# A change to a kernel

A Trainium2 kernel in raw Bass. Each change is traced through the code before it is run; then its result is given, and at the end why.

## The inputs

From the reference program:

~~~python
kernel_name = 'mk_sandwich_d1_jaxref_r4_0cc7bb'
_drawn_inputs = setup_inputs
def setup_inputs(seed: int=0):
    np.random.seed(seed)
    _w = jnp.asarray
    def _L0_attn_setup():
        import jax, jax.numpy as jnp
        import numpy as np
        K_FACTOR = 0.5
        key = jax.random.key(seed)
        k1, k2, k3, k4 = jax.random.split(key, 4)
        B, S, H, I = (1, 512, 1024, 2752)
        x = jax.random.normal(k1, (B, S, H), dtype=jnp.float32)
        w_gate = jax.random.normal(k2, (I, H), dtype=jnp.float32) * 0.02
        w_up = jax.random.normal(k3, (I, H), dtype=jnp.float32) * 0.02
        w_down = jax.random.normal(k4, (H, I), dtype=jnp.float32) * 0.02
        return {'x': x, 'w_gate': w_gate, 'w_up': w_up, 'w_down': w_down}
    _L0_attn_in = _L0_attn_setup()
    def _L0_ffn_setup():
        import jax, jax.numpy as jnp
        import numpy as np
        DIM = 1024
        HID = 2752
        R = 16
        SCALING = 32.0 / 16.0
        def _lora_linear(x, w, a, b):
            base = jnp.einsum('bsd,od->bso', x, w)
            low = jnp.einsum('bsr,or->bso', jnp.einsum('bsd,rd->bsr', x, a), b)
            return base + low * SCALING
        key = jax.random.key(seed)
        ks = jax.random.split(key, 10)
        s_in = 1.0 / np.sqrt(DIM)
        s_hid = 1.0 / np.sqrt(HID)
        return {'x': jax.random.normal(ks[0], (4, 512, DIM), jnp.float32), 'w1': jax.random.normal(ks[1], (HID, DIM), jnp.float32) * s_in, 'w3': jax.random.normal(ks[2], (HID, DIM), jnp.float32) * s_in, 'w2': jax.random.normal(ks[3], (DIM, HID), jnp.float32) * s_hid, 'lora_A1': jax.random.normal(ks[4], (R, DIM), jnp.float32) * s_in, 'lora_B1': jax.random.normal(ks[5], (HID, R), jnp.float32) * 0.02, 'lora_A3': jax.random.normal(ks[6], (R, DIM), jnp.float32) * s_in, 'lora_B3': jax.random.normal(ks[7], (HID, R), jnp.float32) * 0.02, 'lora_A2': jax.random.normal(ks[8], (R, HID), jnp.float32) * s_hid, 'lora_B2': jax.random.normal(ks[9], (DIM, R), jnp.float32) * 0.02}
    _L0_ffn_in = _L0_ffn_setup()
    _d = {'L0_attn_x': _L0_attn_in['x'], 'L0_attn_w_gate': _L0_attn_in['w_gate'], 'L0_attn_w_up': _L0_attn_in['w_up'], 'L0_attn_w_down': _L0_attn_in['w_down'], 'L0_ffn_w1': _L0_ffn_in['w1'], 'L0_ffn_w3': _L0_ffn_in['w3'], 'L0_ffn_w2': _L0_ffn_in['w2'], 'L0_ffn_lora_A1': _L0_ffn_in['lora_A1'], 'L0_ffn_lora_B1': _L0_ffn_in['lora_B1'], 'L0_ffn_lora_A3': _L0_ffn_in['lora_A3'], 'L0_ffn_lora_B3': _L0_ffn_in['lora_B3'], 'L0_ffn_lora_A2': _L0_ffn_in['lora_A2'], 'L0_ffn_lora_B2': _L0_ffn_in['lora_B2']}
    _x0 = _d['L0_attn_x']
    _d['L0_attn_x'] = jax.random.normal(jax.random.fold_in(jax.random.key(seed), 1), (4, 512, 1024), dtype=_x0.dtype)
    del _x0
    return _d
def setup_inputs(seed=0):
    import zlib
    import numpy as np
    out = dict(_drawn_inputs(seed))
    spreads = {}
    factors = {}
    for name, (base, spread) in spreads.items():
        noise = np.random.default_rng([zlib.crc32(name.encode()), seed]).standard_normal(out[name].shape)
        drawn = base * np.exp(spread * noise) if base else spread * noise
        out[name] = jnp.asarray(drawn.astype(out[name].dtype))
    for name, factor in factors.items():
        out[name] = (out[name] * factor).astype(out[name].dtype)
    return out
~~~

## The kernel

This version passes the check below. Parts that the changes do not touch are left out, as marked.

~~~python
from contextlib import ExitStack
import concourse.bass as bass
from concourse import mybir
from concourse.alu_op_type import AluOpType as ALU
F32 = mybir.dt.float32
F32R = mybir.dt.float32r
U32 = mybir.dt.uint32
U8 = mybir.dt.uint8
ACT = mybir.ActivationFunctionType
AX_X = mybir.AxisListType.X
P = 128
TOKENS = 2048
H = 1024
I = 2752
R = 16
KB = H // P
NC = -(-I // P)
NP = NC // 2
NG = 4
TG = TOKENS // NG
TT = TG // P
K_ZERO = I // 2
EPS = 1e-5
LORA_SCALE = 2.0
WT = H
WX = H + P
JG = NC
JU = NC + 2 * NP
JB = 1 + 2 * NC + 2 * NP + 1
JC = JG + JU + JB
def need(eng, sem, value):
    if isinstance(value, int) and value <= 0:
        return
    eng.wait_ge(sem, value)
def jobs_g(g):
    return 0 if isinstance(g, int) and g == 0 else g * JC - JB
def jobs_u(g):
    return g * JC + JG
def jobs_b(g, last):
    return g * JC + 2 * JG + JU - (JG if last else 0)
def prods_g(g):
    return 0 if isinstance(g, int) and g == 0 else g * (4 * NC + 1) - 2 * NC - 1
def prods_u(g):
    return g * (4 * NC + 1) + NC
def prods_b(g, last):
    return g * (4 * NC + 1) + (2 if last else 3) * NC
def blocks_u(g):
    return g * (16 * NP + KB) + 0
def blocks_b(g):
    return g * (16 * NP + KB) + 8 * NP
def chunks_u(g):
    return g * 2 * NC
def chunks_b(g):
    return g * 2 * NC + NC
def ffn_sandwich(nc, x, w_gate, w_up, w_down, w1, w3, w2, lora_a13, lora_b2, out):
    ctx = ExitStack()
    with ctx:
        def sb(name, shape, dt):
            return ctx.enter_context(nc.sbuf_tensor(name, shape, dt))
        def bank(name):
            return ctx.enter_context(nc.psum_tensor(name, [P, 512], F32))
        def sem(name):
            return ctx.enter_context(nc.semaphore(name))
        x_mid = nc.dram_tensor("x_mid", (TOKENS // P, P, H), F32, kind="Internal").ap()
        mag = sb("mag", [P, TT, NC * P], F32)
        sign = sb("sign", [P, NC, TG], U8)
        xa_hi = sb("xa_hi", [P, KB, TG], F32R)
        xa_lo = sb("xa_lo", [P, KB, TG], F32R)
        xb_hi = sb("xb_hi", [P, KB, TG], F32R)
        xb_lo = sb("xb_lo", [P, KB, TG], F32R)
        acc = sb("acc", [P, KB, TG], F32)
        h_hi = sb("h_hi", [P, 2, 2, TG], F32R)
        h_lo = sb("h_lo", [P, 2, 2, TG], F32R)
        raw = [sb(f"raw{i}", [P, WX], F32) for i in range(2)]
        w_hi = [sb(f"w_hi{i}", [P, WX], F32R) for i in range(2)]
        w_lo = [sb(f"w_lo{i}", [P, WX], F32R) for i in range(2)]
        hf = sb("hf", [P, 2, TG], F32)
        sm = sb("sm", [P, TG], F32)
        act_s = sb("act_s", [P, 2, TG], F32)
        row_y = sb("row_y", [P, H], F32)
        row_x = sb("row_x", [P, H], F32)
        lora_in = sb("lora_in", [P, TG], F32R)
        lora_mid = sb("lora_mid", [P, TG], F32R)
        ident = sb("ident", [P, P], F32)
        stats = sb("stats", [P, 2, 6], F32)
        mv = sb("mv", [P, 2], F32)
        ra = sb("ra", [P, 1], F32)
        rb = sb("rb", [P, 1], F32)
        rc = sb("rc", [P, 1], F32)
        cand = sb("cand", [P, TT], U32)
        kth = sb("kth", [P, TT], U32)
        bit = sb("bit", [P, TT], U32)
        below = sb("below", [P, TT], U32)
        cnt = sb("cnt", [P, TT], F32)
        quota = sb("quota", [P, TT], F32)
        bank_a = [bank("bank_a0"), bank("bank_a1")]
        bank_c = [bank("bank_c0"), bank("bank_c1")]
        bank_d = [bank("bank_d0"), bank("bank_d1")]
        bank_t = bank("bank_t")
        bank_l = bank("bank_l")
        ident_ok = sem("ident_ok")
        lora_clear = sem("lora_clear")
        raw_in = [sem("raw_in0"), sem("raw_in1")]
        hi_done = sem("hi_done")
        lo_done = sem("lo_done")
        job_done = sem("job_done")
        gate_silu = sem("gate_silu")
        gate_sign = sem("gate_sign")
        gate_tr = sem("gate_tr")
        mag_done = sem("mag_done")
        masked = sem("masked")
        mask_tr = sem("mask_tr")
        sm_done = sem("sm_done")
        ffn_silu = sem("ffn_silu")
        h_done = sem("h_done")
        h_hi_done = sem("h_hi_done")
        h_lo_done = sem("h_lo_done")
        block_done = sem("block_done")
        acc_done = sem("acc_done")
        low_hi = sem("low_hi")
        low_lo = sem("low_lo")
        y_tr = sem("y_tr")
        y_copied = sem("y_copied")
        row_in = sem("row_in")
        mid_ready = sem("mid_ready")
        mid_out = sem("mid_out")
        out_ready = sem("out_ready")
        out_done = sem("out_done")
        xn_done = sem("xn_done")
        xn_tr = sem("xn_tr")
        xt_hi = sem("xt_hi")
        xt_lo = sem("xt_lo")
        x_t = x.rearrange("(n p) h -> n p h", p=P)
        out_t = out.rearrange("(n p) h -> n p h", p=P)
        def row_loads_p(g):
            return 0 if isinstance(g, int) and g == 0 else TT * (3 * g - 1)
        def row_loads_fa(g):
            return TT * (3 * g + 1)
        def row_loads_fb(g, last):
            return TT * (3 * g + 3) - (TT if last else 0)
        block = ctx.enter_context(nc.Block())
        @block.sync
        def _(sp):
            def tile(j, r, src, n):
                need(sp, lo_done, j - 1)
                sp.dma_start(raw[r][:, 0:n], src).then_inc(raw_in[r], 16)
            def phase_g(g):
                jb = jobs_g(g)
                for r in range(2):
                    tile(jb + r, r, w_gate[r], WT)
                with sp.Fori(1, NP) as q:
                    for r in range(2):
                        tile(jb + 2 * q + r, r, w_gate[2 * q + r], WT)
            def phase_u(g):
                jb = jobs_u(g)
                for r in range(2):
                    tile(jb + r, r, w_up[r], WT)
                with sp.Fori(1, NP) as p:
                    for r in range(2):
                        tile(jb + 4 * p - 2 + r, r, w_up[2 * p + r], WT)
                    for r in range(2):
                        tile(jb + 4 * p + r, r, w_down[2 * p - 2 + r], WT)
                for r in range(2):
                    tile(jb + JU - 2 + r, r, w_down[2 * NP - 2 + r], WT)
            def phase_b(g, last):
                jb = jobs_b(g, last)
                tile(jb, 0, lora_a13, WX)
                for c in range(2):
                    tile(jb + 1 + 2 * c, 1, w1[c], WX)
                    tile(jb + 2 + 2 * c, 0, w3[c], WX)
                with sp.Fori(1, NP) as p:
                    for c in range(2):
                        tile(jb + 6 * p - 1 + 2 * c, 1, w1[2 * p + c], WX)
                        tile(jb + 6 * p + 2 * c, 0, w3[2 * p + c], WX)
                    for j in range(2):
                        tile(jb + 6 * p + 3 + j, 1 - j, w2[2 * p - 2 + j], WX)
                for j in range(2):
                    tile(jb + JB - 3 + j, 1 - j, w2[2 * NP - 2 + j], WX)
                tile(jb + JB - 1, 1, lora_b2, WX)
            phase_g(0)
            phase_u(0)
            with sp.Fori(1, NG) as g:
                phase_g(g)
                phase_b(g - 1, False)
# ... lines 185 to 187 left out
        def _(pe):
            def split_product(dst, r, at, hi, lo, first, last):
                wh, wl = w_hi[r][:, at:at + P], w_lo[r][:, at:at + P]
                nc.tensor.matmul(dst, wh, hi, start=first, stop=False)
                nc.tensor.matmul(dst, wh, lo, start=False, stop=False)
                return nc.tensor.matmul(dst, wl, hi, start=False, stop=last)
            def job_in(dst, j, r, xh, xl, lora=False):
                pe.wait_ge(lo_done, j + 1)
                for k in range(KB):
                    ins = split_product(dst, r, k * P, xh[:, k, :], xl[:, k, :], k == 0,
                                        k == KB - 1 and not lora)
                if lora:
                    nc.tensor.matmul(dst, w_hi[r][:, H:WX], lora_in[:, :], start=False, stop=False)
                    ins = nc.tensor.matmul(dst, w_lo[r][:, H:WX], lora_in[:, :], start=False, stop=True)
                ins.then_inc(job_done, 1)
            def gate_transposes(n, r):
                pe.wait_ge(gate_silu, n + 1)
                need(pe, mag_done, n)
                for t in range(TT):
                    ins = nc.tensor.transpose(bank_t[:, t * P:(t + 1) * P],
                                              act_s[:, r, t * P:(t + 1) * P], ident[:, :])
                ins.then_inc(gate_tr, 1)
            def phase_g(g):
                jb = jobs_g(g)
                n0 = g * NC
                def chunk(c, r, first):
                    if not first:
                        pe.wait_ge(gate_silu, n0 + c - 1)
                    job_in(bank_a[r][:, :], jb + c, r, xa_hi, xa_lo)
                pe.wait_ge(xt_lo, 2 * (2 * TT * g + TT))
                chunk(0, 0, True)
                chunk(1, 1, True)
                gate_transposes(n0, 0)
                with pe.Fori(1, NP) as q:
                    chunk(2 * q, 0, False)
                    gate_transposes(n0 + 2 * q - 1, 1)
                    chunk(2 * q + 1, 1, False)
                    gate_transposes(n0 + 2 * q, 0)
                gate_transposes(n0 + NC - 1, 1)
            def down_job(blocks, j, r, half, slot, p_first, y_before, lora=None):
                pe.wait_ge(lo_done, j + 1)
                if lora is not None:
                    split_product(bank_l[:, :], r, H, h_hi[:, slot, half, :], h_lo[:, slot, half, :], *lora)
                for b in range(4):
                    if p_first and half == 0 and b < 2:
                        need(pe, y_copied, y_before)
                    else:
                        pe.wait_ge(acc_done, blocks + 4 * half + b - 1)
# ... lines 236 to 239 left out
            def phase_u(g):
                jb, c0, bb = jobs_u(g), g * NC, blocks_u(g)
                hb = chunks_u(g)
                def ups(p, j, first):
                    for r in range(2):
                        c = 2 * p + r
                        pe.wait_ge(masked, c0 + c + 1)
                        need(pe, sm_done, c0 + c)
                        for t in range(TT):
                            ins = nc.tensor.transpose(bank_t[:, t * P:(t + 1) * P],
                                                      act_s[:, r, t * P:(t + 1) * P], ident[:, :])
                        ins.then_inc(mask_tr, 1)
                        if not first:
                            pe.wait_ge(h_done, hb + c - 1)
                        job_in(bank_a[r][:, :], j + r, r, xa_hi, xa_lo)
                def downs(p, j, slot, p_first):
                    pe.wait_ge(h_lo_done, hb + 2 * p + 2)
                    for half in range(2):
                        down_job(bb + 8 * p, j + half, half, half, slot, p_first, 4 * TT * g)
                pe.wait_ge(gate_silu, (g + 1) * NC)
                if not (isinstance(g, int) and g == 0):
                    pe.wait_ge(ffn_silu, g * NC)
                ups(0, jb, True)
                ups(1, jb + 2, False)
                downs(0, jb + 4, 0, True)
                with pe.Fori(1, NP // 2) as m:
                    for s in range(2):
                        p = 2 * m + s
                        ups(p, jb + 4 * p - 2, False)
                        downs(p - 1, jb + 4 * p, 1 - s, False)
                ups(NP - 1, jb + 4 * NP - 6, False)
                downs(NP - 2, jb + 4 * NP - 4, 1, False)
                downs(NP - 1, jb + 4 * NP - 2, 0, False)
            def y_transposes(n, blocks):
                pe.wait_ge(acc_done, blocks)
                for t in range(TT):
                    for half in range(2):
                        need(pe, y_copied, 2 * (n + t))
                        for b in range(4):
                            ins = nc.tensor.transpose(bank_d[half][:, b * P:(b + 1) * P],
# ... lines 280 to 282 left out
            def xn_transposes(n, t):
                pe.wait_ge(xn_done, n + t + 1)
                need(pe, xt_lo, 2 * (n + t))
                for half in range(2):
                    for b in range(4):
                        k = 4 * half + b
                        ins = nc.tensor.transpose(bank_a[half][:, b * P:(b + 1) * P],
                                                  row_y[:, k * P:(k + 1) * P], ident[:, :])
                    ins.then_inc(xn_tr, 1)
            def prepare_a(g):
                for t in range(TT):
                    xn_transposes(2 * TT * g, t)
            def finish_a(g):
                for t in y_transposes(2 * TT * g, blocks_u(g) + 8 * NP):
                    xn_transposes(2 * TT * g + TT, t)
            def finish_b(g):
                for _ in y_transposes(2 * TT * g + TT, blocks_b(g) + 8 * NP + KB):
                    pass
            def phase_b(g, last):
                jb, bb, hb = jobs_b(g, last), blocks_b(g), chunks_b(g)
                n0 = g * NC
                pe.wait_ge(xt_lo, 2 * (2 * TT * g + 2 * TT))
                pe.wait_ge(gate_silu, (g + 1 if last else g + 2) * NC)
                pe.wait_ge(lo_done, jb + 1)
                need(pe, low_lo, 2 * g)
                for k in range(KB):
                    ins = split_product(bank_l[:, :], 0, k * P, xb_hi[:, k, :], xb_lo[:, k, :],
                                        k == 0, k == KB - 1)
                ins.then_inc(job_done, 1)
                def pairs(p, j, first):
                    for c in range(2):
                        if not first:
                            pe.wait_ge(ffn_silu, n0 + 2 * p + c - 1)
                        job_in(bank_a[c][:, :], j + 2 * c, 1, xb_hi, xb_lo, True)
                        if not first:
                            pe.wait_ge(h_done, hb + 2 * p + c - 1)
                        job_in(bank_c[c][:, :], j + 2 * c + 1, 0, xb_hi, xb_lo, True)
                def downs(p, j, slot, p_first, p_last=False):
                    pe.wait_ge(h_lo_done, hb + 2 * p + 2)
                    for half in range(2):
                        down_job(bb + 8 * p, j + half, 1 - half, half, slot, p_first,
                                 4 * TT * g + 2 * TT, (p_first and half == 0, p_last and half == 1))
                pe.wait_ge(low_lo, 2 * g + 1)
                pairs(0, jb + 1, True)
                pairs(1, jb + 5, False)
                downs(0, jb + 9, 0, True)
                with pe.Fori(1, NP // 2) as m:
                    for s in range(2):
                        p = 2 * m + s
                        pairs(p, jb + 6 * p - 1, False)
                        downs(p - 1, jb + 6 * p + 3, 1 - s, False)
                pairs(NP - 1, jb + 6 * NP - 7, False)
                downs(NP - 2, jb + 6 * NP - 3, 1, False)
                downs(NP - 1, jb + JB - 3, 0, False, True)
                pe.wait_ge(low_lo, 2 * g + 2)
                pe.wait_ge(lo_done, jb + JB)
                for b in range(KB):
                    pe.wait_ge(acc_done, bb + 8 * NP + b - 1)
                    nc.tensor.matmul(bank_d[b % 2][:, :], w_hi[1][:, b * P:(b + 1) * P], lora_mid[:, :],
                                     start=True, stop=False)
                    ins = nc.tensor.matmul(bank_d[b % 2][:, :], w_lo[1][:, b * P:(b + 1) * P],
                                           lora_mid[:, :], start=False, stop=True)
                    ins.then_inc(block_done, 1)
# ... lines 346 to 360 left out
        def _(act):
# ... lines 362 to 368 left out
            def phase_g(g, width):
                jb, n0, pb = jobs_g(g), g * NC, prods_g(g)
                def chunk(c, r, n, first):
                    w_high(jb + c + 2, r, n, job_done, pb + c + 1)
                    if first:
                        need(act, h_done, g * 2 * NC - NC if not isinstance(g, int) else 0)
                    else:
                        act.wait_ge(gate_tr, n0 + c - 1)
                        act.wait_ge(gate_sign, n0 + c - 1)
                    nc.scalar.activation(act_s[:, r, :], bank_a[r][:, :], ACT.Silu).then_inc(gate_silu, 1)
                def magnitude(c):
                    act.wait_ge(gate_tr, n0 + c + 1)
                    nc.scalar.activation(mag[:, :, bass.ds(c * P, P)],
                                         bank_t[:, :].rearrange("p (t i) -> p t i", t=TT),
                                         ACT.Abs).then_inc(mag_done, 1)
                chunk(0, 0, WT, True)
                chunk(1, 1, WT, True)
                magnitude(0)
                with act.Fori(1, NP - 1) as q:
                    chunk(2 * q, 0, WT, False)
                    magnitude(2 * q - 1)
                    chunk(2 * q + 1, 1, WT, False)
                    magnitude(2 * q)
                chunk(NC - 2, 0, width, False)
                magnitude(NC - 3)
                chunk(NC - 1, 1, width, False)
                magnitude(NC - 2)
                magnitude(NC - 1)
            def phase_u(g):
                jb, pb, bb, hb = jobs_u(g), prods_u(g), blocks_u(g), chunks_u(g)
                def ups(p, j, slot):
                    for r in range(2):
                        w_high(j + r + 2, r, WT, job_done, pb + 2 * p + r + 1)
                        h_high(hb + 2 * p + r, slot, r)
                def downs(p, j, n):
                    for half in range(2):
                        w_high(j + half + 2, half, n, block_done, bb + 8 * p + 4 * half + 4)
                ups(0, jb, 0)
                ups(1, jb + 2, 1)
                downs(0, jb + 4, WT)
                with act.Fori(1, NP // 2) as m:
                    for s in range(2):
                        p = 2 * m + s
                        ups(p, jb + 4 * p - 2, s)
                        downs(p - 1, jb + 4 * p, WT)
                ups(NP - 1, jb + 4 * NP - 6, 0)
                downs(NP - 2, jb + 4 * NP - 4, WT)
                downs(NP - 1, jb + 4 * NP - 2, WX)
            def phase_b(g, last):
                jb, pb, bb, hb = jobs_b(g, last), prods_b(g, last), blocks_b(g), chunks_b(g)
                n0 = g * NC
                w_high(jb + 2, 0, WX, job_done, pb + 1)
                nc.scalar.activation(lora_in[:, :], bank_l[:, :], ACT.Copy, scale=LORA_SCALE).then_inc(low_hi, 1)
                def pairs(p, j, slot, first):
                    for c in range(2):
                        k = 2 * p + c
                        w_high(j + 2 * c + 2, 1, WX, job_done, pb + 2 * k + 2)
                        if first:
                            act.wait_ge(gate_sign, (g + 1 if last else g + 2) * NC)
                        else:
                            act.wait_ge(h_done, hb + k - 1)
                        nc.scalar.activation(act_s[:, c, :], bank_a[c][:, :], ACT.Silu).then_inc(ffn_silu, 1)
                        w_high(j + 2 * c + 3, 0, WX, job_done, pb + 2 * k + 3)
                        h_high(hb + k, slot, c)
                def downs(p, j, n):
                    for half in range(2):
                        w_high(j + half + 2, 1 - half, WX, block_done, bb + 8 * p + 4 * half + 4)
                pairs(0, jb + 1, 0, True)
                pairs(1, jb + 5, 1, False)
                downs(0, jb + 9, WX)
                with act.Fori(1, NP // 2) as m:
                    for s in range(2):
                        p = 2 * m + s
                        pairs(p, jb + 6 * p - 1, s, False)
                        downs(p - 1, jb + 6 * p + 3, WX)
                pairs(NP - 1, jb + 6 * NP - 7, 0, False)
                downs(NP - 2, jb + 6 * NP - 3, WX)
                w_high(jb + JB - 1, 1, WX, block_done, bb + 8 * NP - 4)
                if not last:
                    w_high(jb + JB, 0, WT, block_done, bb + 8 * NP)
                act.wait_ge(block_done, bb + 8 * NP)
                nc.scalar.activation(lora_mid[:, :], bank_l[:, :], ACT.Copy, scale=LORA_SCALE).then_inc(low_hi, 1)
                if not last:
                    w_high(jb + JB + 1, 1, WT, block_done, bb + 8 * NP + KB)
            def x_high(dst, n, t):
                for half in range(2):
# ... lines 455 to 458 left out
            def y_copy(n, t):
                for half in range(2):
                    act.wait_ge(y_tr, 2 * (n + t) + half + 1)
                    nc.scalar.activation(row_y[:, half * 512:half * 512 + 512], bank_d[half][:, :],
                                         ACT.Copy).then_inc(y_copied, 1)
            def prepare_a(g):
                n = 2 * TT * g
                for t in range(TT):
                    need(act, xn_done, n + t)
                    if t == 0:
                        need(act, mid_out, 16 * TT * g)
                    act.dma_start(row_x[:, :], x_t[TT * g + t]).then_inc(row_in, 16)
                    x_high(xa_hi, n, t)
            def finish_a(g):
                n = 2 * TT * g + TT
                for t in range(TT):
                    act.wait_ge(xn_done, n + t)
                    need(act, mid_out, 16 * (TT * g + t))
                    if t == 0:
                        need(act, out_done, 16 * TT * g)
                    act.dma_start(row_x[:, :], x_t[TT * g + t]).then_inc(row_in, 16)
                    act.wait_ge(xn_tr, 2 * (n + t))
                    y_copy(2 * TT * g, t)
                    act.wait_ge(mid_ready, TT * g + t + 1)
                    act.dma_start(x_mid[TT * g + t], row_x[:, :]).then_inc(mid_out, 16)
                    x_high(xb_hi, n, t)
            def finish_b(g, last):
                for t in range(TT):
                    if t == 0:
                        before = 2 * TT * (g + 1) + (0 if last else TT)
                        act.wait_ge(xn_done, before)
                        act.wait_ge(xn_tr, 2 * before)
                        act.wait_ge(mid_out, 16 * TT * (g + 1))
                    need(act, out_done, 16 * (TT * g + t))
                    act.dma_start(row_x[:, :], x_mid[TT * g + t]).then_inc(row_in, 16)
                    need(act, out_ready, TT * g + t)
                    y_copy(2 * TT * g + TT, t)
                    act.wait_ge(out_ready, TT * g + t + 1)
                    act.dma_start(out_t[TT * g + t], row_x[:, :]).then_inc(out_done, 16)
            act.wait_ge(lora_clear, 2)
            for r in range(2):
# ... lines 500 to 503 left out
            finish_a(0)
            with act.Fori(1, NG) as g:
                prepare_a(g)
                phase_g(g, WX)
# ... lines 508 to 512 left out
            finish_b(NG - 1, True)
            act.wait_ge(out_done, 16 * TT * NG)
            act.wait_ge(mid_out, 16 * TT * NG)
        @block.gpsimd
        def _(pool):
            def w_low(j, r, n):
                pool.wait_ge(hi_done, j + 1)
                nc.gpsimd.tensor_tensor(w_lo[r][:, 0:n], raw[r][:, 0:n], w_hi[r][:, 0:n],
                                        ALU.subtract).then_inc(lo_done, 1)
            def h_low(n, slot, r):
                pool.wait_ge(h_hi_done, n + 1)
                nc.gpsimd.tensor_tensor(h_lo[:, slot, r, :], hf[:, r, :], h_hi[:, slot, r, :],
                                        ALU.subtract).then_inc(h_lo_done, 1)
            def phase_g(g, width):
                jb = jobs_g(g)
                with pool.Fori(0, NP - 1) as q:
                    for r in range(2):
                        w_low(jb + 2 * q + r + 2, r, WT)
                for r in range(2):
                    w_low(jb + NC + r, r, width)
            def phase_u(g):
                jb, hb = jobs_u(g), chunks_u(g)
                def ups(p, j, slot):
                    for r in range(2):
                        w_low(j + r + 2, r, WT)
                        h_low(hb + 2 * p + r, slot, r)
                def downs(j, n):
                    for half in range(2):
                        w_low(j + half + 2, half, n)
                ups(0, jb, 0)
                ups(1, jb + 2, 1)
                downs(jb + 4, WT)
                with pool.Fori(1, NP // 2) as m:
                    for s in range(2):
                        p = 2 * m + s
                        ups(p, jb + 4 * p - 2, s)
                        downs(jb + 4 * p, WT)
                ups(NP - 1, jb + 4 * NP - 6, 0)
                downs(jb + 4 * NP - 4, WT)
                downs(jb + 4 * NP - 2, WX)
            def phase_b(g, last):
                jb, hb = jobs_b(g, last), chunks_b(g)
                w_low(jb + 2, 0, WX)
                def pairs(p, j, slot):
                    for c in range(2):
                        w_low(j + 2 * c + 2, 1, WX)
                        w_low(j + 2 * c + 3, 0, WX)
                        h_low(hb + 2 * p + c, slot, c)
                def downs(j):
                    for half in range(2):
                        w_low(j + half + 2, 1 - half, WX)
                pairs(0, jb + 1, 0)
                pairs(1, jb + 5, 1)
                downs(jb + 9)
                with pool.Fori(1, NP // 2) as m:
                    for s in range(2):
                        p = 2 * m + s
                        pairs(p, jb + 6 * p - 1, s)
                        downs(jb + 6 * p + 3)
                pairs(NP - 1, jb + 6 * NP - 7, 0)
                downs(jb + 6 * NP - 3)
                w_low(jb + JB - 1, 1, WX)
                if not last:
                    w_low(jb + JB, 0, WT)
                    w_low(jb + JB + 1, 1, WT)
# ... lines 578 to 586 left out
            phase_u(0)
            with pool.Fori(1, NG) as g:
                phase_g(g, WX)
                phase_b(g - 1, False)
# ... lines 591 to 593 left out
        def _(dve):
            def statistics(row):
                for i in range(2):
                    nc.vector.bn_stats(stats[:, i, :], row[:, i * 512:(i + 1) * 512])
                dve.drain()
                nc.vector.bn_aggr(mv[:, :], stats[:, :, :])
                dve.drain()
                nc.vector.tensor_scalar(ra[:, :], mv[:, 1:2], EPS, None, ALU.add)
                dve.drain()
                nc.vector.tensor_scalar(rb[:, :].bitcast(mybir.dt.int32), ra[:, :].bitcast(mybir.dt.int32),
                                        -0.5, float(0x5F3759DF), ALU.mult, ALU.add)
                dve.drain()
                for _ in range(4):
                    nc.vector.tensor_scalar(rc[:, :], rb[:, :], rb[:, :], ra[:, :], ALU.mult, ALU.mult)
                    dve.drain()
                    nc.vector.tensor_scalar(rc[:, :], rc[:, :], -0.5, 1.5, ALU.mult, ALU.add)
                    dve.drain()
                    nc.vector.tensor_tensor(rb[:, :], rb[:, :], rc[:, :], ALU.mult)
                    dve.drain()
            def normalise(dst, src):
                return nc.vector.tensor_scalar(dst[:, :], src[:, :], mv[:, 0:1], rb[:, :],
                                               ALU.subtract, ALU.mult)
            def x_low(hi, lo, n, t):
                for half in range(2):
                    dve.wait_ge(xt_hi, 2 * (n + t) + half + 1)
                    s = (slice(None), slice(4 * half, 4 * half + 4), slice(t * P, (t + 1) * P))
                    nc.vector.tensor_tensor(lo[s], bank_a[half][:, :].rearrange("p (k i) -> p k i", k=4),
                                            hi[s].bitcast(F32), ALU.subtract).then_inc(xt_lo, 1)
            def prepare_a(g):
                n = 2 * TT * g
                for t in range(TT):
                    dve.wait_ge(row_in, 16 * (row_loads_p(g) + t + 1))
                    statistics(row_x)
                    need(dve, xn_tr, 2 * (n + t))
                    normalise(row_y, row_x).then_inc(xn_done, 1)
                    x_low(xa_hi, xa_lo, n, t)
            def finish_a(g):
                n = 2 * TT * g + TT
                for t in range(TT):
                    dve.wait_ge(y_copied, 2 * (2 * TT * g + t + 1))
                    statistics(row_y)
                    normalise(row_y, row_y)
                    dve.drain()
                    dve.wait_ge(row_in, 16 * (row_loads_fa(g) + t + 1))
                    nc.vector.tensor_tensor(row_x[:, :], row_x[:, :], row_y[:, :], ALU.add).then_inc(mid_ready, 1)
                    dve.drain()
                    statistics(row_x)
                    normalise(row_y, row_x).then_inc(xn_done, 1)
                    x_low(xb_hi, xb_lo, n, t)
            def finish_b(g, last):
                for t in range(TT):
                    dve.wait_ge(y_copied, 2 * (2 * TT * g + TT + t + 1))
                    statistics(row_y)
                    normalise(row_y, row_y)
                    dve.drain()
                    dve.wait_ge(row_in, 16 * (row_loads_fb(g, last) + t + 1))
                    nc.vector.tensor_tensor(row_x[:, :], row_x[:, :], row_y[:, :], ALU.add).then_inc(out_ready, 1)
            def phase_g(g):
                n0 = g * NC
                def signs(c, r):
                    dve.wait_ge(gate_silu, n0 + c + 1)
                    nc.vector.tensor_scalar(sign[:, c, :] if isinstance(c, int) else sign[:, bass.ds(c, 1), :],
                                            act_s[:, r, :] if isinstance(c, int) else act_s[:, r:r + 1, :],
                                            0.0, None, ALU.is_ge).then_inc(gate_sign, 1)
                with dve.Fori(0, NP) as q:
                    for r in range(2):
                        signs(2 * q + r, r)
            def count_below(bound):
                junk = [row_y[:, :].bitcast(U8)[:, 0:I], row_x[:, :].bitcast(U8)[:, 0:I]]
                for t in range(TT):
                    nc.vector.tensor_scalar(junk[t % 2], mag[:, t, 0:I], bound[:, t:t + 1].bitcast(F32), None,
                                            ALU.is_lt, ALU.add, accum_out=cnt[:, t:t + 1])
                    dve.drain()
            def mask_rows(g):
                dve.wait_ge(mag_done, (g + 1) * NC)
                dve.wait_ge(xn_tr, 2 * (2 * TT * g + TT))
                need(dve, out_done, 16 * TT * g)
                nc.vector.memset(kth[:, :], 0)
                nc.vector.memset(bit[:, :], 1 << 30)
                nc.vector.memset(cand[:, :], 1 << 30)
                dve.drain()
                with dve.Fori(0, 31):
                    count_below(cand)
                    nc.vector.tensor_scalar(below[:, :], cnt[:, :], float(K_ZERO), None, ALU.is_lt)
                    dve.drain()
                    nc.vector.copy_predicated(kth[:, :], below[:, :], cand[:, :])
                    nc.vector.tensor_scalar(bit[:, :], bit[:, :], 1, None, ALU.logical_shift_right)
                    dve.drain()
                    nc.vector.tensor_tensor(cand[:, :], kth[:, :], bit[:, :], ALU.bitwise_or)
                    dve.drain()
                count_below(kth)
                nc.vector.tensor_scalar(quota[:, :], cnt[:, :], -1.0, float(K_ZERO), ALU.mult, ALU.add)
                dve.drain()
                S = 344
                eq, cum, keep = row_y[:, 0:S], row_x[:, 0:S], row_x[:, S:2 * S]
                last = row_x[:, 2 * S:2 * S + 1]
                for t in range(TT):
                    nc.vector.memset(last, 0.0)
                    dve.drain()
                    with dve.Fori(0, I // S) as i:
                        m = mag[:, t, bass.ds(i * S, S)]
                        nc.vector.tensor_scalar(eq, m, kth[:, t:t + 1].bitcast(F32), None, ALU.is_equal)
                        dve.drain()
                        nc.vector.tensor_tensor_scan(cum, eq, eq, last, ALU.add, ALU.bypass)
                        dve.drain()
                        nc.vector.tensor_copy(last, cum[:, S - 1:S])
                        nc.vector.scalar_tensor_tensor(keep, cum, quota[:, t:t + 1], eq, ALU.is_le, ALU.mult)
                        dve.drain()
                        nc.vector.scalar_tensor_tensor(m, keep, 0.0, m, ALU.is_equal, ALU.mult)
                        dve.drain()
            def add_blocks(blocks, p_first, n, y_before):
                for b in range(n):
                    dve.wait_ge(block_done, blocks + b + 1)
                    dst = acc[:, b, :]
                    if p_first:
                        need(dve, y_tr, y_before)
                        ins = nc.vector.tensor_copy(dst, bank_d[b % 2][:, :])
                    else:
                        dve.wait_ge(acc_done, blocks + b - KB + 1)
                        ins = nc.vector.tensor_tensor(dst, dst, bank_d[b % 2][:, :], ALU.add)
                    ins.then_inc(acc_done, 1)
            def phase_u(g):
                c0, pb, bb, hb = g * NC, prods_u(g), blocks_u(g), chunks_u(g)
                def mask(c, r):
                    for t in range(TT):
                        m = mag[:, t, bass.ds(c * P, P)]
                        ins = nc.vector.scalar_tensor_tensor(act_s[:, r, t * P:(t + 1) * P], m,
                                                             kth[:, t:t + 1].bitcast(F32), m,
                                                             ALU.is_ge, ALU.mult)
                    ins.then_inc(masked, 1)
                def ups(p, masks=True):
                    for r in range(2):
                        c = 2 * p + r
                        dve.wait_ge(mask_tr, c0 + c + 1)
                        need(dve, h_done, hb + c)
                        nc.vector.scalar_tensor_tensor(sm[:, :], sign[:, c, :], 0.5,
                                                       bank_t[:, :], ALU.subtract, ALU.mult).then_inc(sm_done, 1)
                        dve.wait_ge(sm_done, c0 + c + 1)
                        dve.wait_ge(job_done, pb + c + 1)
                        need(dve, h_lo_done, hb + c - 1)
                        nc.vector.scalar_tensor_tensor(hf[:, r, :], sm[:, :], 2.0, bank_a[r][:, :],
                                                       ALU.mult, ALU.mult).then_inc(h_done, 1)
                        if masks:
                            mask(c + 2, r)
                mask(0, 0)
                mask(1, 1)
                ups(0)
                ups(1)
                add_blocks(bb, True, 2 * 4, 4 * TT * g)
                with dve.Fori(2, NP - 1) as p:
                    ups(p)
                    add_blocks(bb + 8 * p - 8, False, 8, 0)
                ups(NP - 1, False)
                add_blocks(bb + 8 * NP - 16, False, 8, 0)
                add_blocks(bb + 8 * NP - 8, False, 8, 0)
            def lora_low(dst, n):
                dve.wait_ge(low_hi, n + 1)
                nc.vector.scalar_tensor_tensor(dst[64:P, :], bank_l[64:P, :], LORA_SCALE,
                                               dst[64:P, :].bitcast(F32), ALU.mult,
                                               ALU.subtract).then_inc(low_lo, 1)
            def phase_b(g, last):
                pb, bb, hb = prods_b(g, last), blocks_b(g), chunks_b(g)
                n0 = g * NC
                lora_low(lora_in, 2 * g)
                def pairs(p):
                    for r in range(2):
                        c = 2 * p + r
                        dve.wait_ge(ffn_silu, n0 + c + 1)
                        dve.wait_ge(job_done, pb + 2 * c + 3)
                        need(dve, h_lo_done, hb + c - 1)
                        nc.vector.tensor_tensor(hf[:, r, :], act_s[:, r, :], bank_c[r][:, :],
                                                ALU.mult).then_inc(h_done, 1)
                pairs(0)
                pairs(1)
                add_blocks(bb, True, 8, 4 * TT * g + 2 * TT)
                with dve.Fori(2, NP) as p:
                    pairs(p)
                    add_blocks(bb + 8 * p - 8, False, 8, 0)
                add_blocks(bb + 8 * NP - 8, False, 8, 0)
                lora_low(lora_mid, 2 * g + 1)
                add_blocks(bb + 8 * NP, False, 8, 0)
            prepare_a(0)
            phase_g(0)
            mask_rows(0)
            phase_u(0)
            finish_a(0)
            with dve.Fori(1, NG) as g:
                prepare_a(g)
                phase_g(g)
                phase_b(g - 1, False)
                finish_b(g - 1, False)
                mask_rows(g)
                phase_u(g)
                finish_a(g)
            phase_b(NG - 1, True)
            finish_b(NG - 1, True)
def kernel(**inputs):
    import numpy as np
    import concourse.bacc as bacc
    from concourse.bass_utils import run_bass_kernel_spmd
    a = {k: np.ascontiguousarray(v) for k, v in inputs.items()}
    x = a["L0_attn_x"]
    pad = NC * P - I
    def in_tiles(w, lora=None, rows=()):
        w = np.pad(w, ((0, pad), (0, 0))).reshape(NC, P, KB, P).transpose(0, 3, 2, 1).reshape(NC, P, H)
        if lora is None:
            return np.ascontiguousarray(w)
        b = np.zeros((NC, P, P), w.dtype)
        t = np.pad(lora, ((0, pad), (0, 0))).reshape(NC, P, R).transpose(0, 2, 1)
        for at in rows:
            b[:, at:at + R] = t
        return np.concatenate([w, b], 2)
    def down_tiles(w, lora=None):
        w = np.pad(w, ((0, 0), (0, pad))).reshape(2, 512, NP, 2, P).transpose(2, 0, 4, 3, 1).reshape(NC, P, H)
        if lora is None:
            return np.ascontiguousarray(w)
        b = np.zeros((NC, P, P), w.dtype)
        t = np.pad(lora, ((0, 0), (0, pad))).reshape(R, NC, P).transpose(1, 2, 0)
        for at in (0, 64):
            b[:, :, at:at + R] = t
        return np.concatenate([w, b], 2)
    a13 = np.zeros((P, KB, P), x.dtype)
    for at, name in ((0, "L0_ffn_lora_A1"), (32, "L0_ffn_lora_A3"), (64, "L0_ffn_lora_A1"),
                     (96, "L0_ffn_lora_A3")):
        a13[:, :, at:at + R] = a[name].reshape(R, KB, P).transpose(2, 1, 0)
    a13 = np.concatenate([a13.reshape(P, H), np.zeros((P, P), x.dtype)], 1)
    b2 = np.zeros((P, WX), x.dtype)
    for at in (0, 64):
        b2[at:at + R, 0:H] = a["L0_ffn_lora_B2"].T
    arrays = {
        "x": x.reshape(TOKENS, H),
# ... lines 825 to 834 left out
    ins = {k: nc.dram_tensor(k, v.shape, mybir.dt.from_np(v.dtype), kind="ExternalInput").ap()
           for k, v in arrays.items()}
    out = nc.dram_tensor("out", (TOKENS, H), F32, kind="ExternalOutput").ap()
# ... lines 838 to 841 left out
~~~

## The check

Each version is built for the chip and then run in the instruction-level simulator with its race detector on. The run must end, and the outputs must be finite and agree with the reference within bounds. A version can fail by a data race, a semaphore race, a deadlock, NaN or inf, wrong values, a read of memory that it has not written, or a refusal by the build. The simulator fills memory that was never written with NaN and refuses most reads of bytes that still belong to an earlier tile.

## Change 1, to the kernel above

~~~diff
--- before.py
+++ after.py
@@ -21,6 +21,10 @@
 TT = TG // P
 K_ZERO = I // 2
 EPS = 1e-5
+Q = I // 4
+GUESS = 0.75
+STEPS = 8
+AIM = 3.5
 LORA_SCALE = 2.0
 WT = H
 WX = H + P
@@ -93,6 +97,25 @@
         below = sb("below", [P, TT], U32)
         cnt = sb("cnt", [P, TT], F32)
         quota = sb("quota", [P, TT], F32)
+        at = sb("at", [P, TT], F32)
+        at_old = sb("at_old", [P, TT], F32)
+        cnt_old = sb("cnt_old", [P, TT], F32)
+        best = sb("best", [P, TT], F32)
+        best_cnt = sb("best_cnt", [P, TT], F32)
+        d_at = sb("d_at", [P, TT], F32)
+        d_cnt = sb("d_cnt", [P, TT], F32)
+        alt = sb("alt", [P, TT], F32)
+        less = sb("less", [P, TT], F32)
+        flag = sb("flag", [P, TT], U32)
+        tops = sb("tops", [P, 4 * 8], F32)
+        top8 = sb("top8", [P, 8], F32)
+        picked = sb("picked", [P, 8], F32)
+        nxt = sb("nxt", [P, TT], F32)
+        rank = sb("rank", [P, 8], F32)
+        bad = sb("bad", [P, 32], F32)
+        bad_t = sb("bad_t", [P, 32], F32)
+        bad_q = sb("bad_q", [P, 1], F32)
+        bad_i = sb("bad_i", [P, 1], U32)
         bank_a = [bank("bank_a0"), bank("bank_a1")]
         bank_c = [bank("bank_c0"), bank("bank_c1")]
         bank_d = [bank("bank_d0"), bank("bank_d1")]
@@ -661,19 +684,103 @@
             def count_below(bound):
                 junk = [row_y[:, :].bitcast(U8)[:, 0:I], row_x[:, :].bitcast(U8)[:, 0:I]]
                 for t in range(TT):
-                    nc.vector.tensor_scalar(junk[t % 2], mag[:, t, 0:I], bound[:, t:t + 1].bitcast(F32), None,
+                    nc.vector.tensor_scalar(junk[t % 2], mag[:, t, 0:I], bound[:, t:t + 1], None,
                                             ALU.is_lt, ALU.add, accum_out=cnt[:, t:t + 1])
-                    dve.drain()
-            def mask_rows(g):
+                    if t % 2:
+                        dve.drain()
+            def search_start(g):
                 dve.wait_ge(mag_done, (g + 1) * NC)
                 dve.wait_ge(xn_tr, 2 * (2 * TT * g + TT))
-                need(dve, out_done, 16 * TT * g)
+                junk = [row_y, row_x]
+                for t in range(TT):
+                    for i in range(4):
+                        nc.vector.tensor_scalar(junk[i % 2][:, 0:Q], mag[:, t, i * Q:(i + 1) * Q], 1.0, None,
+                                                ALU.mult, ALU.add, accum_out=tops[:, 4 * t + i:4 * t + i + 1])
+                        if i % 2:
+                            dve.drain()
+                nc.vector.tensor_reduce(at[:, :], tops[:, 0:4 * TT].rearrange("p (t i) -> p t i", i=4), AX_X, ALU.add)
+                nc.vector.memset(at_old[:, :], 0.0)
+                nc.vector.memset(cnt_old[:, :], 0.0)
+                nc.vector.memset(best[:, :], 0.0)
+                nc.vector.memset(best_cnt[:, :], 4.0 * I)
+                dve.drain()
+                nc.vector.tensor_scalar(at[:, :], at[:, :], GUESS / I, None, ALU.mult)
+                dve.drain()
+            def search_step():
+                count_below(at)
+                nc.vector.tensor_tensor(less[:, :], cnt[:, :], best_cnt[:, :], ALU.is_lt)
+                nc.vector.tensor_tensor(d_cnt[:, :], cnt[:, :], cnt_old[:, :], ALU.subtract)
+                nc.vector.tensor_tensor(d_at[:, :], at[:, :], at_old[:, :], ALU.subtract)
+                nc.vector.tensor_scalar(alt[:, :], cnt[:, :], 1.0, None, ALU.add)
+                dve.drain()
+                nc.vector.scalar_tensor_tensor(flag[:, :], cnt[:, :], float(K_ZERO), less[:, :], ALU.is_ge, ALU.mult)
+                nc.vector.tensor_scalar(below[:, :], d_cnt[:, :], 0.0, None, ALU.is_equal)
+                dve.drain()
+                nc.vector.copy_predicated(best[:, :], flag[:, :], at[:, :])
+                nc.vector.copy_predicated(best_cnt[:, :], flag[:, :], cnt[:, :])
+                nc.vector.copy_predicated(d_at[:, :], below[:, :], at[:, :])
+                nc.vector.copy_predicated(d_cnt[:, :], below[:, :], alt[:, :])
+                nc.vector.tensor_scalar(less[:, :], cnt[:, :], -1.0, K_ZERO + AIM, ALU.mult, ALU.add)
+                nc.vector.tensor_copy(at_old[:, :], at[:, :])
+                nc.vector.tensor_copy(cnt_old[:, :], cnt[:, :])
+                dve.drain()
+                nc.vector.reciprocal(alt[:, :], d_cnt[:, :])
+                nc.vector.tensor_tensor(d_at[:, :], d_at[:, :], less[:, :], ALU.mult)
+                dve.drain()
+                nc.vector.tensor_tensor(d_at[:, :], d_at[:, :], alt[:, :], ALU.mult)
+                dve.drain()
+                nc.vector.tensor_tensor(at[:, :], at[:, :], d_at[:, :], ALU.add)
+                dve.drain()
+            def search_pick(tiles):
+                for t in tiles:
+                    for i in range(4):
+                        part = (row_y, row_x)[i % 2][:, 0:Q]
+                        m = mag[:, t, i * Q:(i + 1) * Q]
+                        nc.vector.scalar_tensor_tensor(part, m, best[:, t:t + 1], m, ALU.is_lt, ALU.mult)
+                        dve.drain()
+                        nc.vector.max(tops[:, i * 8:(i + 1) * 8], part)
+                    if t == 0:
+                        nc.vector.tensor_scalar(less[:, :], best_cnt[:, :], -float(K_ZERO), None, ALU.add)
+                        nc.vector.tensor_scalar(alt[:, :], best_cnt[:, :], 1.0 - K_ZERO, None, ALU.add)
+                    dve.drain()
+                    nc.vector.max(top8[:, :], tops[:, :])
+                    dve.drain()
+                    nc.vector.scalar_tensor_tensor(picked[:, :], rank[:, :], less[:, t:t + 1], top8[:, :],
+                                                   ALU.is_equal, ALU.mult, accum_out=kth[:, t:t + 1].bitcast(F32))
+                    dve.drain()
+                    nc.vector.scalar_tensor_tensor(picked[:, :], rank[:, :], alt[:, t:t + 1], top8[:, :],
+                                                   ALU.is_equal, ALU.mult, accum_out=nxt[:, t:t + 1])
+                    dve.drain()
+            def search_end():
+                nc.vector.tensor_scalar(below[:, :], less[:, :], 0.0, None, ALU.is_equal)
+                dve.drain()
+                nc.vector.copy_predicated(kth[:, :], below[:, :], best[:, :].bitcast(U32))
+                dve.drain()
+                nc.vector.tensor_tensor(alt[:, :], nxt[:, :], kth[:, :].bitcast(F32), ALU.is_lt)
+                dve.drain()
+                nc.vector.scalar_tensor_tensor(alt[:, :], less[:, :], 7.5, alt[:, :], ALU.is_lt, ALU.mult)
+                dve.drain()
+                nc.vector.tensor_scalar(alt[:, :], alt[:, :], 1.0, None, ALU.is_lt)
+                dve.drain()
+                nc.vector.tensor_reduce(bad[:, 0:1], alt[:, :], AX_X, ALU.max)
+                dve.drain()
+                nc.vector.transpose(bad_t[:, :], bad[:, :])
+                dve.drain()
+                nc.vector.tensor_reduce(bad_q[:, :], bad_t[:, :], AX_X, ALU.max)
+                dve.drain()
+                nc.vector.tensor_copy(bad_i[:, :], bad_q[:, :])
+                dve.drain()
+                n = [nc.vector.value_load(bad_i[q:q + 1, 0:1], min_val=0, max_val=1) for q in range(0, P, 32)]
+                with dve.If(n[0] + n[1] + n[2] + n[3] > 0):
+                    search_all()
+                dve.drain()
+            def search_all():
                 nc.vector.memset(kth[:, :], 0)
                 nc.vector.memset(bit[:, :], 1 << 30)
                 nc.vector.memset(cand[:, :], 1 << 30)
                 dve.drain()
                 with dve.Fori(0, 31):
-                    count_below(cand)
+                    count_below(cand[:, :].bitcast(F32))
                     nc.vector.tensor_scalar(below[:, :], cnt[:, :], float(K_ZERO), None, ALU.is_lt)
                     dve.drain()
                     nc.vector.copy_predicated(kth[:, :], below[:, :], cand[:, :])
@@ -681,7 +788,7 @@
                     dve.drain()
                     nc.vector.tensor_tensor(cand[:, :], kth[:, :], bit[:, :], ALU.bitwise_or)
                     dve.drain()
-                count_below(kth)
+                count_below(kth[:, :].bitcast(F32))
                 nc.vector.tensor_scalar(quota[:, :], cnt[:, :], -1.0, float(K_ZERO), ALU.mult, ALU.add)
                 dve.drain()
                 S = 344
@@ -701,6 +808,12 @@
                         dve.drain()
                         nc.vector.scalar_tensor_tensor(m, keep, 0.0, m, ALU.is_equal, ALU.mult)
                         dve.drain()
+            def search(g):
+                search_start(g)
+                for _ in range(STEPS):
+                    search_step()
+                search_pick(range(TT))
+                search_end()
             def add_blocks(blocks, p_first, n, y_before):
                 for b in range(n):
                     dve.wait_ge(block_done, blocks + b + 1)
@@ -764,17 +877,29 @@
                         nc.vector.tensor_tensor(hf[:, r, :], act_s[:, r, :], bank_c[r][:, :],
                                                 ALU.mult).then_inc(h_done, 1)
                 pairs(0)
+                if not last:
+                    search_start(g + 1)
                 pairs(1)
                 add_blocks(bb, True, 8, 4 * TT * g + 2 * TT)
-                with dve.Fori(2, NP) as p:
+                with dve.Fori(2, NP - 1) as p:
                     pairs(p)
+                    if not last:
+                        search_step()
                     add_blocks(bb + 8 * p - 8, False, 8, 0)
+                pairs(NP - 1)
+                add_blocks(bb + 8 * NP - 16, False, 8, 0)
+                if not last:
+                    search_pick(range(TT))
+                    search_end()
                 add_blocks(bb + 8 * NP - 8, False, 8, 0)
                 lora_low(lora_mid, 2 * g + 1)
                 add_blocks(bb + 8 * NP, False, 8, 0)
+            for i in range(8):
+                nc.vector.memset(rank[:, i:i + 1], float(i + 1))
+            nc.vector.memset(bad[:, :], 0.0)
             prepare_a(0)
             phase_g(0)
-            mask_rows(0)
+            search(0)
             phase_u(0)
             finish_a(0)
             with dve.Fori(1, NG) as g:
@@ -782,7 +907,6 @@
                 phase_g(g)
                 phase_b(g - 1, False)
                 finish_b(g - 1, False)
-                mask_rows(g)
                 phase_u(g)
                 finish_a(g)
             phase_b(NG - 1, True)
~~~

### Trace

1. The hunks, in order.
 - Constants: `Q = I // 4` = 688, `GUESS`, `STEPS = 8`, `AIM = 3.5`.
 - Nineteen small SBUF tensors: `at` … `bad_i`. No new bank or semaphore.
 - `count_below`: `bound` used without bitcast; drain only when `t % 2`.
 - `mask_rows` is split into `search_start`, `search_step`, `search_pick`, `search_end` and `search_all` (the old bit search). The `out_done` wait is gone; the `mag_done` and `xn_tr` waits move to `search_start`.
 - `search(g)`: the whole chain in one go.
 - DVE `phase_b`: start after `pairs(0)`, a step per loop trip, pick and end before the last `pairs` product blocks are added; the loop ends at `NP - 1`.
 - DVE prologue: `rank` and `bad` memsets; `search(0)` replaces `mask_rows(0)`; `mask_rows(g)` is removed from the main loop.

2. Numbers. NC = ceil(2752/128) = 22, NP = 11, TT = 4, KB = 8, K_ZERO = 1376. Old DVE loop: p = 2..10, adding at `bb + 8p - 8`, so bb+8 … bb+72. New loop: p = 2..9, adding bb+8 … bb+64; then `pairs(10)`, `bb + 8 * NP - 16` = bb+72, then bb+80, then bb+88. Same sequence. Trips p = 2..9 give 8 steps, equal to `STEPS`.

3. Could the moved search deadlock? Its only waits are `mag_done >= (g + 1) * NC` and `xn_tr >= 2 * (2 * TT * g + TT)`. In loop trip g, `phase_b(g - 1)` calls `search_start(g)`. ACT runs every `magnitude` of `phase_g(g)` before its `phase_b`, and those depend on PE gate transposes and on DVE `signs`, both earlier in program order. The `xn_tr` value comes from `prepare_a(g)`: for g = 1, 2*(8+4) = 24. Neither needs anything later on DVE. No cycle.

4. Is the removed `out_done` wait still needed? It protected `row_x` from the out DMA of `finish_b(g-1)`, which formerly preceded the search. Now the search runs before that `finish_b`. The preceding out DMAs are those of `finish_b(g-2)`; ACT's `finish_a(g-1)` waits `need(act, out_done, 16 * TT * g)` under its own index before loading `row_x`. The mid DMA of `finish_a(g-1)` reads `row_x` too; `prepare_a(g)` has `need(act, mid_out, 16 * TT * g)` before its load, and DVE then waits `row_in`. Both readers precede the search.

5. Does ACT touch `row_x` or `row_y` while the search uses them? In `finish_b(g-1)`, ACT loads `row_x` after waits on `xn_done`, `xn_tr` and `mid_out`, none of which comes after the search. The earlier ACT line `act.wait_ge(block_done, bb + 8 * NP)` decides. The last product block, p = 10, half 1, b = 3, is preceded on PE by `acc_done >= bb+80+4+3-1` = bb+86. `acc_done` passes bb+80 only through `add_blocks(bb + 8 * NP - 8, ...)`, issued after `search_end`, whose last line is `dve.drain()`. So the load follows every search access. The rest of `down_job` is left out, but the wait is printed.

6. `row_y` before the search: PE reads it in `xn_transposes`; `search_start` waits for all eight half-row increments of `prepare_a(g)`. `row_y` after: ACT's `y_copy` waits `y_tr`, which needs the final `acc_done`. `act_s`: `mask` overwrites it in `phase_u`; its gate-transpose readers are covered by `mag_done`, still waited on, and the FFN readers of it are DVE's own `pairs`, followed by many drains.

7. `finish_b` followed directly by `phase_u`: the out DMA may still read `row_x`. `phase_u` on DVE uses `mag`, `kth`, `act_s`, `sm`, `hf`, `acc`, not `row_x`. The next writer is ACT's `finish_a(g)`, with `out_done` at t = 0. That closes.

8. Same-engine hazards; the Trainium skill's Vector page says that back-to-back DVE operations without a wait do not make a read-after-write safe.
 - `count_below`: t = 0 writes `row_y`, t = 1 writes `row_x`, drain; t = 2, 3 likewise. `cnt` columns are distinct, and a drain follows t = 3.
 - `search_start`: i = 0..3 alternates the rows and drains at odd i; `tops` columns 0..15 are drained before the reduce; `at` is drained before scaling.
 - `search_step`: `less`, `d_cnt`, `d_at`, `alt` → drain → `flag`, `below` → drain → the four predicated copies. `less` is then rewritten after its read by `flag` was drained. `at_old` and `cnt_old` are rewritten after the subtractions were drained. Each multiply and the add to `at` has its drain.
 - `search_pick`: `part` is drained before `nc.vector.max`; `row_y` at i = 2 is rewritten after the drain of i = 1, which covers the max at i = 0. `tops`, `less` and `alt` are drained before use, and `top8` and both accumulators too.
 No undrained dependency remains.

9. First writers. `rank` columns and `bad` are memset in the prologue, with the drains of `prepare_a(0)` before use. `bad` columns 1..31 keep zero. `tops` 16..31 is written by `max` before the 32-wide read. `at_old`, `cnt_old`, `best`, `best_cnt` are memset per search. `nxt` and `kth` get each column by accumulator. Nothing is read unwritten.

10. Can the secant make inf? `d_cnt` zero is replaced by cnt + 1 > 0, with `d_at` = `at`. So `reciprocal` never sees zero. The target 1379.5 is never an integer count. Growth at cnt = 0 is at most about 1380 per step, about 1e25 in 8 steps; finite. A row that does not converge keeps best_cnt = 4·I or some large excess.

11. Is the picked threshold the same set? The old search finds the 1376th smallest and zeroes enough equals, while `mask` keeps m >= kth. The new one needs the 1377th smallest. With L = best_cnt − 1376, the rank-L entry of the descending top 8 below `best` is the (best_cnt − L + 1) = 1377th smallest. For L = 3: best_cnt 1379, third from the top is the 1377th. For L = 0 no rank matches and `best` is copied in; exactly 1376 values lie below it. L = 7 uses rank 8 for `nxt`, the last available; `less < 7.5` rejects L = 8. `nxt` is the 1376th, and `nxt < kth` rules out a tie. The four quarter maxima hold the global top 8. Correct without a tie.

12. What if a row is rejected? `alt` becomes 1, `bad` column 0 takes the row maximum, and the 32×32 block transpose puts each quadrant's flags in partitions 0, 32, 64, 96. The max leaves one flag there, which is converted to integer. `value_load` at those four partitions follows a drain. The sum > 0 runs `search_all`, the old search, for all rows. It rewrites `kth` and edits `mag`; no semaphore is inside the branch, so skipping it changes no count. Were the scalar-tensor accumulator not a sum, rows with a zero `kth` would fail `nxt < kth` and fall back too.

13. Operand legality. Pointer scalars are F32 [P, 1]; predicates are U32; the transpose is [128, 32] in 32×32 blocks, which the Trainium skill's Vector page allows. All operands are SBUF and start at partition 0, so two-input quadrants agree. The loads start at quadrant boundaries.

14. Space, from the declarations: `mag` 45056, `sign` 11264, four x tensors 65536, `acc` 16384, h 16384, weights 27648, `hf`+`sm`+`act_s` 10240, rows 8192, lora 4096, `ident` 512, the remainder 164: 205476 bytes. The additions are about 700 bytes. Against about 208 KiB this leaves over 6 KiB, even with modest padding.

15. Weighing. The riskiest new access is the use of `row_x` as scratch in `phase_b`, against ACT's load in `finish_b`; `act.wait_ge(block_done, bb + 8 * NP)` through `acc_done` closes it. The builder's acceptance of the runtime branch and of the new instruction forms is the remaining uncertainty. No fault was found; the forecast is a pass.

Verdict before the run: it passes the check (chance of passing: 85 in 100).

### Result

The version passed the check.

## Why change 1 passed

A near version deadlocked:

~~~text
DeadlockException: Deadlock detected!
simulate(): machine quiescent with 15 timeline(s) still parked — deadlock:
  Core 0: DVE waits for ACT, ACT waits for DVE.
  The program has branches, so an instruction said to be still to come may never run.
  Core 0: DVE is stuck at I-8898 (TensorScalarPtr, kernel.py:698): out_done (Sem128) is 0 and must be >= 64. ACT I-5888 (DMACopy, kernel.py:520) would add 16, but comes 119 instructions after I-5514, where ACT is stuck; 7 more instructions would add to it.
  Core 0: ACT is stuck at I-5514 (Activation, kernel.py:391): h_done (Sem115) is 24 and must be >= 25. DVE I-8874 (TensorTensor, kernel.py:878) adds 1 on each pass o
~~~

From that version to this one:

~~~diff
--- before.py
+++ after.py
@@ -692,5 +692,4 @@
                 dve.wait_ge(mag_done, (g + 1) * NC)
                 dve.wait_ge(xn_tr, 2 * (2 * TT * g + TT))
-                need(dve, out_done, 16 * TT * g)
                 junk = [row_y, row_x]
                 for t in range(TT):
~~~

The easiest place to break was the search's move from after `finish_b(g - 1, False)` into `phase_b`, because it uses `row_x` and `row_y` as scratch. The near version kept `need(dve, out_done, 16 * TT * g)` in `search_start`. For g = 1 that is 64, yet the four out DMAs that would raise it are issued by ACT in `finish_b(0)`, after ACT's `phase_b(0)`. DVE stopped there after `pairs(0)`, with `h_done` at 22 + 2 = 24. ACT needed 25, likely in the left-out `h_high` for chunk 24 (`hb` + 2), which DVE adds only in `pairs(1)`. Each waited for the other, as the message says.

This version deletes that wait, and order still holds. Out DMAs of earlier groups are finished before ACT's `finish_a(g - 1)` loads `row_x`, through its own `need(act, out_done, 16 * TT * g)`, in which `g` is that call's argument, g - 1; DVE then follows `row_in`. The coming load of `finish_b(g - 1)` follows `act.wait_ge(block_done, bb + 8 * NP)`, which needs `acc_done` from the add issued after `search_end`. In the kernel before the change, `mask_rows(g)` stood after `finish_b(g - 1)`, so the same wait could be met. The rule comes from the code and the message: a wait must not precede, in an engine's program, the work its own increment depends on.

On a chip. No chip run of this version is shown, and a pass in the simulator leaves that open.

The trace in hindsight. The forecast was right. Steps 4 and 5 decided it: step 4 shows the removed `out_done` wait is covered by `finish_a`'s own wait, and step 5 that ACT's later load cannot overtake the search (`bb+86` against `bb+80`). Step 3 found no cycle, but did not say that the old wait would have made one. Step 5 leaned on the partly left-out `down_job`, though its wait is printed; step 6 took the `y_tr` link without the left-out end of `y_transposes`. The pass settles step 15's doubt about the builder accepting the branch and the new instruction forms. Whether the fallback `search_all` ran is not shown.

To carry over. When a block of work moves earlier in one engine's program, recheck each wait that moves with it: find where the increment is issued and whether that issue needs something the moved engine does only later, and, if the wait is dropped, name the other wait that still protects the buffer.
